# A change to a kernel

A Trainium2 kernel in raw Bass. Each change is traced through the code before it is run; then its result is given, and at the end why.

## The inputs

The reference program's inputs, by name, type and shape:

~~~text
x: float32 [32, 128, 128]
ctx_768: float32 [32, 128, 96]
L0_xattn_ln1_g: float32 [128]
L0_xattn_ln1_b: float32 [128]
L0_xattn_Wq1: float32 [128, 1024]
L0_xattn_Wk1: float32 [128, 1024]
L0_xattn_Wv1: float32 [128, 1024]
L0_xattn_Wo1: float32 [1024, 128]
L0_xattn_bo1: float32 [128]
L0_xattn_ln2_g: float32 [128]
L0_xattn_ln2_b: float32 [128]
L0_xattn_Wq2: float32 [128, 1024]
L0_xattn_Wk2: float32 [96, 1024]
L0_xattn_Wv2: float32 [96, 1024]
L0_xattn_Wo2: float32 [1024, 128]
L0_xattn_bo2: float32 [128]
L0_xattn_ln3_g: float32 [128]
L0_xattn_ln3_b: float32 [128]
L0_xattn_Wp: float32 [128, 1024]
L0_xattn_bp: float32 [1024]
L0_xattn_Wf2: float32 [512, 128]
L0_xattn_bf2: float32 [128]
L1_xattn_Wq: float32 [128, 128]
L1_xattn_bq: float32 [128]
L1_xattn_Wk: float32 [96, 128]
L1_xattn_bk: float32 [128]
L1_xattn_Wv: float32 [96, 128]
L1_xattn_bv: float32 [128]
L1_xattn_Wo: float32 [128, 128]
L1_xattn_bo: float32 [128]
L1_xattn_ln_g: float32 [128]
L1_xattn_ln_b: float32 [128]
L1_xattn_W1: float32 [128, 512]
L1_xattn_b1: float32 [512]
L1_xattn_W2: float32 [512, 128]
L1_xattn_b2: float32 [128]
L2_xattn_Wq: float32 [128, 1024]
L2_xattn_Wk: float32 [96, 1024]
L2_xattn_Wv: float32 [96, 1024]
L2_xattn_Wo: float32 [1024, 128]
L2_xattn_bo: float32 [128]
L2_xattn_gamma: float32 [128]
L2_xattn_beta: float32 [128]
L3_xattn_Wq: float32 [128, 128]
L3_xattn_Wk: float32 [128, 96]
L3_xattn_Wv: float32 [128, 96]
L3_xattn_Wo: float32 [128, 128]
L3_xattn_bo: float32 [128]
~~~

## The kernel

This version passes the check below. Parts that the changes do not touch are left out, as marked.

~~~python
from contextlib import ExitStack
from dataclasses import dataclass
import concourse.bass as bass
from concourse import mybir
FP32 = mybir.dt.float32
ALU = mybir.AluOpType
ACT = mybir.ActivationFunctionType
AX = mybir.AxisListType
BATCHES, TOKENS, DIM = 32, 128, 128
CTX = 96
HEADS = 16
WIDE = 64
NARROW = DIM // HEADS
# ... lines 14 to 55 left out
        for _, _, engine in order:
            self.per_step[engine] += 1
        self.engine = {name: engine for fills in (order, *other_orders.values()) for name, _, engine in fills}
# ... lines 59 to 74 left out
        engine, base = self.at_fill[n]
# ... lines 76 to 79 left out
        self.nth, self.fill, self.at_fill, self.engine = {}, {}, [], {}
        seen = {"act": 0, "dve": 0}
        for name, b, engine in fills:
# ... lines 83 to 94 left out
def pipeline(engine, step, first, last, steady_first, steady_last, before_loop=lambda: None):
# ... lines 96 to 105 left out
def keep_clock(nc, to, ident, count):
    for _ in range(count):
        nc.tensor.matmul(to, ident[:, :], ident[:, :], start=True, stop=True)
def build(nc, a, out):
    ctx = ExitStack()
    with ctx:
        def sb(name, shape):
            return ctx.enter_context(nc.sbuf_tensor(name, shape, FP32))
        def sem(name):
            return ctx.enter_context(nc.semaphore(name))
        x = sb("x", [TOKENS, BATCHES, DIM])
        ctxT = sb("ctxT", [CTX + 1, BATCHES, TOKENS])
        ident = sb("ident", [128, 128])
# ... lines 119 to 170 left out
        with nc.Block() as block:
# ... lines 172 to 178 left out
            def _(pool):
                nc.gpsimd.memset(ident[:, :], 0.0).then_inc(consts_ready, 1)
                pool.wait_ge(consts_ready, 1)
                nc.gpsimd.affine_select(out=ident[:, :], in_=ident[:, :], compare_op=ALU.not_equal, fill=1.0,
# ... lines 183 to 240 left out
        def set_masks(pool):
# ... lines 242 to 252 left out
            nc.gpsimd.tensor_tensor(quad_mask[:, :], head_mask[:, 0:4], head_mask[:, 4:8],
                                    ALU.add).then_inc(mask_ready, 1)
            pool.wait_ge(mask_ready, steps + 1)
        ALL = 16
        with nc.sbuf_tensor("ctx_rows", [TOKENS, BATCHES, CTX], FP32) as ctx_rows:
            with nc.allow_non_contiguous_dma(reason="a few hundred bias elements, once"):
# ... lines 259 to 271 left out
                wide_attention(nc, "L0", [first, second], x,
                               {0: (loaded["x_first"], ALL), 2: (loaded["x_early"], ALL), "rest": (loaded["x"], ALL)},
                               ctxT, ident, minus_half, eps, setup, later_loads)
# ... lines 275 to 283 left out
        feed_forward(nc, "L0ff", x, x, wp, wf2, bp, bias["L0ff"], norm["ln3"], ident, minus_half, eps, gated=True,
                     waits=[(loaded["L0ff"], loads["L0ff"])])
        with nc.sbuf_tensor("y", [TOKENS, BATCHES, DIM], FP32) as y:
            text = Layer("L1", W["L1", "q"], W["L1", "k"], W["L1", "v"], W["L1", "o"], bias["L1"],
                         scale=NARROW ** -0.5, kv_rows=CTX + 1, q_bias=bq)
            text_attention(nc, text, x, y, ctxT, ident, quad_mask, [(loaded["L1"], loads["L1"])],
                           first_context_blocks)
            feed_forward(nc, "L1ff", x, y, w1, w2, b1, bias["L1ff"], norm["L1_ln"], ident, minus_half, eps, gated=False,
# ... lines 292 to 296 left out
        wide_and_narrow(nc, wide, narrow, x, ctxT, ctx_blocks, ident, minus_half, eps, quad_mask,
# ... lines 298 to 306 left out
def wide_attention(nc, name, layers, x, x_loaded, ctxT, ident, minus_half, eps, setup, sync_program):
# ... lines 308 to 327 left out
    GROUP = 4
# ... lines 329 to 337 left out
    with ExitStack() as ctx:
        def sb(tile, shape):
            return ctx.enter_context(nc.sbuf_tensor(f"{name}_{tile}", shape, FP32))
        def sem(signal):
            return ctx.enter_context(nc.semaphore(f"{name}_{signal}"))
# ... lines 343 to 376 left out
        exp_ready = [sem("exp_ready_0"), sem("exp_ready_1")]
# ... lines 378 to 397 left out
        def steps(engine, step, before_loop=lambda n: None):
# ... lines 399 to 452 left out
        def _(pe):
            keep_clock(nc, scores[:, 0, 0, 0, :], ident, START_COUNT)
# ... lines 455 to 461 left out
            def score(at, s):
# ... lines 463 to 465 left out
                if at.n >= 1:
                    if s == 0:
                        pe.wait_ge(exp_ready[0], at.times(2, 0))
# ... lines 469 to 525 left out
            def transpose_probs(at, s):
                pe.wait_ge(divided, at.times(2, s + 1))
                for n in (2 * s, 2 * s + 1):
                    to = start_fill(f"T{n}", at)
                    for i in range(GROUP):
                        last = nc.tensor.transpose(to[:, TOKENS * i:TOKENS * (i + 1)],
                                                   slot_probs(at, s)[:, GROUP * (n % 2) + i, :], ident[:, :])
                    filled_by(last, f"T{n}")
            def transpose_h(at):
                pe.wait_ge(rows_h_ready, at.times(1, 1))
                filled_by(nc.tensor.transpose(start_fill("hT", at)[:, 0:TOKENS], rows_h[:, :], ident[:, :]), "hT")
# ... lines 537 to 545 left out
            def turn_context(at, n):
# ... lines 547 to 549 left out
                for k in range(4):
                    last = nc.tensor.transpose(to[0:CTX, TOKENS * k:TOKENS * (k + 1)], setup.ctx_rows[:, 4 * n + k, :],
                                               ident[:, :])
                filled_by(last, f"ctx{n}")
            def turn_weights(at):
                await_all(pe, setup.weights_loaded)
                to = start_fill("weights", at)
                for n, (stored, _, cols) in enumerate(setup.weights):
                    last = nc.tensor.transpose(to[0:cols, DIM * n:DIM * (n + 1)], stored[:, 0:cols], ident[:, :])
# ... lines 559 to 588 left out
        def _(act):
# ... lines 590 to 592 left out
            def exponentiate_0(at, r):
# ... lines 594 to 604 left out
                done.then_inc(exp_ready[0], 1)
            def exponentiate_1(at):
                act.wait_ge(shifted, at.times(1, 1))
                nc.scalar.activation(slot_probs(at, 1), slot_probs(at, 1), ACT.Exp,
                                     scale=layer_of(at).scale).then_inc(exp_ready[1], 1)
# ... lines 610 to 654 left out
        def _(dve):
# ... lines 656 to 663 left out
            def normalise(at):
# ... lines 665 to 669 left out
                nc.vector.tensor_scalar(rows_h[:, :], x[:, batch(at), :], moments[:, p, 0:1], rstd[:, p, :],
                                        ALU.subtract, ALU.mult).then_inc(rows_h_ready, 1)
# ... lines 672 to 677 left out
            def negate_maxima(at):
                if at.n >= 1:
                    dve.wait_ge(exp_ready[0], at.times(2, 0))
                nc.vector.tensor_scalar(neg_max[:, :], row_max[:, 0, :], -layer_of(at).scale, None,
                                        ALU.mult).then_inc(neg_max_ready, 1)
# ... lines 683 to 686 left out
            def add_up(at):
                dve.wait_ge(exp_ready[1], at.times(1, 1))
                nc.vector.tensor_reduce(sums[:, :, 1, :], slot_probs(at, 1).rearrange("p (r i) k -> p r i k", r=2),
                                        AX.X, ALU.add).then_inc(sum_ready, 1)
            def invert(at, s):
                if s == 0:
                    dve.wait_ge(exp_ready[0], at.times(2, 2))
# ... lines 694 to 706 left out
            def turned_h(at):
# ... lines 708 to 711 left out
                nc.vector.tensor_scalar(hT[:, at.n // 2 % 2, at.n % 2, :], bank("hT", at)[:, 0:TOKENS],
                                        norm[0][:, :], norm[1][:, :], ALU.mult, ALU.add).then_inc(emptied["dve"], 1)
            def finish(at):
                await_filled(dve, "Wo", at)
                dve.wait_ge(x_bias_ready, at.times(1, 1))
                nc.vector.tensor_tensor(x[:, batch(at), :], bank("Wo", at)[:, 0:DIM], x_bias[:, at.n % 2, :],
                                        ALU.add).then_inc(emptied["dve"], 1)
# ... lines 719 to 744 left out
                if here(t, 1) and (t.i is not None or (t.n + 1, 1) not in by_pe):
                    turn_squares(t.plus(1), 1)
                if here(t, 2):
                    invert(t.plus(2), 0)
                if here(t, 6):
                    normalise(t.plus(6))
                if here(t, 7):
                    statistics(t.plus(7))
                if here(t, 2):
                    add_up(t.plus(2))
                    invert(t.plus(2), 1)
                if here(t, 2) and (t.i is not None or (t.n + 2, 0) not in by_pe):
                    turn_squares(t.plus(2), 0)
            def before_loop(n):
                if n == 0:
                    dve.wait_ge(*x_loaded["rest"])
            steps(dve, step, before_loop)
        @block.gpsimd
        def _(pool):
            def inverse_deviation(at):
                p = at.n % 2
                pool.wait_ge(moments_ready, at.times(1, 1))
                if at.n >= 2:
                    pool.wait_ge(rows_h_ready, at.times(1, -1))
                nc.gpsimd.tensor_tensor(var_eps[:, p, :], moments[:, p, 1:2], eps[:, :], ALU.add).then_inc(var_ready, 1)
                pool.wait_ge(var_ready, at.times(1, 1))
                nc.gpsimd.tensor_tensor(rstd[:, p, :], var_eps[:, p, :], minus_half[:, :],
                                        ALU.pow).then_inc(rstd_ready, 1)
            def add_bias(at):
                if starts_layer(at):
                    await_all(pool, layer_of(at).rest_loaded)
                if at.n >= 2:
                    await_emptied(pool, "Wo", at.plus(-2))
                nc.gpsimd.tensor_tensor(x_bias[:, at.n % 2, :], x[:, batch(at), :], layer_of(at).bias[:, :],
                                        ALU.add).then_inc(x_bias_ready, 1)
            def stage_context(at):
                if at.i is None and batch(at) % 4 == 0:
                    n = batch(at) // 4
                    await_emptied(pool, f"ctx{n}", At(min(t for t in turns if n in turns[t])))
                if contexts_before[at.n // BATCHES] + at.n % BATCHES >= 4 or at.i is not None:
                    await_filled(pool, "v1", at.plus(-4))
                nc.gpsimd.tensor_copy(cT[:, at.n // 2 % 2, at.n % 2, :], ctxT[0:CTX, batch(at), :]).then_inc(cT_ready, 1)
            def divide(at, s):
                pool.wait_ge(inverted[s], at.times(1, 1))
                to = slot_probs(at, s).rearrange("p (r i) k -> p r i k", r=2)
                nc.gpsimd.tensor_tensor(to, to, inv_sum[:, :, s, :].unsqueeze(3)
                                        .to_broadcast([TOKENS, 2, GROUP, TOKENS]), ALU.mult).then_inc(divided, 1)
            def step(t):
                if here(t, 5) and layer_of(t.plus(5)).from_context:
                    stage_context(t.plus(5))
                if here(t, 1):
                    add_bias(t.plus(1))
                if here(t, 2):
                    divide(t.plus(2), 0)
                if here(t, 7):
                    inverse_deviation(t.plus(7))
                if here(t, 2):
                    divide(t.plus(2), 1)
                if t.i is None and t.n - min(turns) in range(4):
                    pool.wait_ge(divided, t.plus(2).times(2, 2))
                    setup.set_ones_row(pool, t.n - min(turns))
                if t.n == max(turns):
                    setup.set_masks(pool)
            def before_loop(n):
                if n == 1:
                    await_emptied(pool, "ctx7", At(max(turns)))
            steps(pool, step, before_loop)
def text_attention(nc, N, x, dst, ctxT, ident, quad_mask, waits, sync_program):
    GROUP = 4
    QUAD = DIM // 4
    SKEW = 48
    SPAN = 2 * NARROW
    PAIRS = HEADS // 2
    S_BANKS = T_BANKS = 3
    T_ORDER = (2, 3, 0, 1)
    BY_DVE = 3
    STEPS = range(-5, BATCHES + 3)
    def real(b):
        return 0 <= b < BATCHES
    def numbered(parts):
# ... lines 825 to 831 stand in the diff
        def sem(name):
            return ctx.enter_context(nc.semaphore(f"{N.name}_{name}"))
        hoT = sb("hoT", [128, 2, 2, TOKENS])
        qk = sb("qk", [128, 2, 2, TOKENS])
        q_part = sb("q_part", [128, 4, 2, TOKENS])
        k_apart = sb("k_apart", [128, 4, GROUP, TOKENS])
        maxima = sb("maxima", [TOKENS, 2, 4, GROUP, NARROW])
        exps = sb("exps", [TOKENS, 2, HEADS, TOKENS])
        v = sb("v", [TOKENS, 2, PAIRS, 2, SKEW])
        weighed = sb("weighed", [128, 2, TOKENS])
        inverse = sb("inverse", [TOKENS, HEADS, 1])
        rows_o = sb("rows_o", [TOKENS, HEADS, NARROW])
        half_mask = sb("half_mask", [128, 2])
        half_bias = sb("half_bias", [128, 2])
        table_loader = sb("table_loader", [TOKENS, 1])
        s_banks = ctx.enter_context(nc.psum_tensor(f"{N.name}_s_banks", [TOKENS, S_BANKS, GROUP, TOKENS], FP32))
        t_banks = ctx.enter_context(nc.psum_tensor(f"{N.name}_t_banks", [TOKENS, T_BANKS, GROUP, TOKENS], FP32))
        a_bank = ctx.enter_context(nc.psum_tensor(f"{N.name}_a_bank", [128, GROUP, TOKENS], FP32))
        b_bank = ctx.enter_context(nc.psum_tensor(f"{N.name}_b_bank", [128, GROUP, TOKENS], FP32))
        masks_ready = sem("masks_ready")
# ... lines 852 to 857 stand in the diff
        inverted = sem("inverted")
        block = ctx.enter_context(nc.Block())
        def s_bank(b, g):
            return s_banks[:, (4 * b + g) % S_BANKS, :, :]
        def t_nth(b, g):
            return 4 * b + T_ORDER.index(g)
        def t_bank(b, g):
            return t_banks[:, t_nth(b, g) % T_BANKS, :, :]
        @block.sync
        def _(sp):
            sync_program(sp)
        @block.tensor
        def _(pe):
            keep_clock(nc, s_banks[:, 0, 0, :], ident, START_COUNT)
            for semaphore, value in waits:
                pe.wait_ge(semaphore, value)
            def scores_for_max(b, g, h):
                part = slice(QUAD * g, QUAD * (g + 1))
                if h == 0:
                    if g == 0:
                        if b < 2:
                            keep_clock(nc, t_banks[:, T_BANKS - 1, 0, :], ident, 3)
                        pe.wait_ge(parts_ready, b + 1)
                    if 4 * b + g >= S_BANKS:
                        pe.wait_ge(max_ready, 4 * b + g + 1 - S_BANKS)
                last = nc.tensor.matmul(s_bank(b, g)[:, 2 * (1 - h):2 * (1 - h) + 2, :],
                                        q_part[part, b % 4, h, :], k_apart[part, b % 4, 2 * h:2 * h + 2, :],
                                        start=True, stop=True, tile_position=(QUAD * g, 0))
                if h == 1:
                    last.then_inc(s_full, 1)
# ... lines 888 to 894 stand in the diff
                                        q_part[part, b % 4, j // 2, :],
                                        start=True, stop=True, tile_position=(QUAD * g, 0))
                if j == GROUP - 1:
                    last.then_inc(t_full, 1)
            def both_scores(t, s_groups, t_groups):
                for h in range(2):
                    if real(t + 2):
                        for g in s_groups:
                            scores_for_max(t + 2, g, h)
                    if real(t):
                        for j in (2 * h, 2 * h + 1):
                            for g in t_groups:
                                scores_less_max(t, g, j)
# ... lines 908 to 917 stand in the diff
                pe.wait_ge(a_empty, nth_a["PV", t] - 1)
                for half in range(2):
                    for e in range(2):
                        for c in range(4):
                            pair = 4 * half + c
                            last = nc.tensor.matmul(a_bank[QUAD * c:QUAD * (c + 1), half, :],
                                                    v[:, b % 2, pair, :, :].rearrange("p e k -> p (e k)")
                                                    [:, QUAD * e:QUAD * (e + 1)],
                                                    exps[:, b % 2, 2 * pair + e, :],
                                                    start=e == 0, stop=e == 1, tile_position=(0, QUAD * c))
                last.then_inc(a_full, 1)
            def turn(t):
                if t < 0:
                    keep_clock(nc, t_banks[:, T_BANKS - 1, 0, :], ident, 2)
                if nth_a["turn", t] > 1:
                    pe.wait_ge(a_empty, nth_a["turn", t] - 1)
                if real(t + 5):
                    last = nc.tensor.transpose(a_bank[:, 0, :], x[:, t + 5, :], ident[:, :])
                if real(t - 2):
                    pe.wait_ge(b_empty, nth_b["D", t - 1])
                    last = nc.tensor.transpose(a_bank[:, 1, :], rows_o[:, :, :].rearrange("p h d -> p (h d)"),
# ... lines 939 to 945 stand in the diff
                                            start=True, stop=True)
                if real(t - 1):
                    pe.wait_ge(a_empty, nth_a["PV", t])
                    for half in range(2):
                        last = nc.tensor.transpose(b_bank[:, half, :], weighed[:, half, :], ident[:, :])
                last.then_inc(b_full, 1)
            def project(t):
                if t < 0:
                    keep_clock(nc, t_banks[:, T_BANKS - 1, 0, :], ident, 2)
                pe.wait_ge(a_empty, nth_a["qkv", t] - 1)
                if real(t + 4):
                    nc.tensor.matmul(a_bank[:, 0, :], N.wq[:, :], hoT[:, (t - 1) % 2, 0, :], start=True, stop=True)
                    last = nc.tensor.matmul(a_bank[:, 1, :], N.wk[0:N.kv_rows, :], ctxT[0:N.kv_rows, t + 4, :],
                                            start=True, stop=True)
                if real(t + 1):
                    last = nc.tensor.matmul(a_bank[:, 2, :], ctxT[0:N.kv_rows, t + 1, :], N.wv[0:N.kv_rows, :],
                                            start=True, stop=True)
# ... lines 963 to 973 stand in the diff
                    turn_back_and_out(t)
                if ("qkv", t) in nth_a:
                    project(t)
        @block.scalar
        def _(act):
            nc.scalar.activation(table_loader[:, :], ident[:, 0:1], ACT.Exp)
            def exponentiate(b, g):
                act.wait_ge(t_full, t_nth(b, g) + 1)
                nc.scalar.activation(exps[:, b % 2, GROUP * g:GROUP * (g + 1), :].rearrange("p h q -> p (h q)"),
                                     t_bank(b, g).rearrange("p j q -> p (j q)"), ACT.Exp,
                                     scale=N.scale).then_inc(exp_ready, 1)
            def weighed_out(t):
                act.wait_ge(a_full, nth_a["PV", t])
                nc.scalar.activation(weighed[:, :, :].rearrange("p b q -> p (b q)"),
                                     a_bank[:, 0:2, :].rearrange("p b q -> p (b q)"), ACT.Copy).then_inc(a_empty, 1)
            def turned(t):
                act.wait_ge(a_full, nth_a["turn", t])
                low, high = (0 if real(t + 5) else 1), (2 if real(t - 2) else 1)
                nc.scalar.activation(hoT[:, t % 2, low:high, :].rearrange("p a q -> p (a q)"),
                                     a_bank[:, low:high, :].rearrange("p a q -> p (a q)"),
                                     ACT.Copy).then_inc(a_empty, 1)
            def projected(t):
                act.wait_ge(a_full, nth_a["qkv", t])
                if real(t + 1):
                    if t + 1 == 0:
                        act.wait_ge(cleared, 3)
                    done = nc.scalar.activation(v[:, (t + 1) % 2, :, :, 0:NARROW],
                                                a_bank[:, 2, :].rearrange("p (c e d) -> p c e d", e=2, d=NARROW),
                                                ACT.Copy)
                if real(t + 4):
                    if t + 4 >= 2:
                        act.wait_ge(parts_ready, t + 4 - 1)
                    done = nc.scalar.activation(qk[:, t % 2, :, :].rearrange("p a q -> p (a q)"),
                                                a_bank[:, 0:2, :].rearrange("p a q -> p (a q)"), ACT.Copy)
                done.then_inc(a_empty, 1)
            for t in STEPS:
                if real(t):
                    exponentiate(t, 2)
                    exponentiate(t, 3)
                if ("PV", t) in nth_a:
                    weighed_out(t)
                if ("turn", t) in nth_a:
                    turned(t)
                if real(t):
                    exponentiate(t, 0)
                    exponentiate(t, 1)
                if ("qkv", t) in nth_a:
                    projected(t)
        @block.vector
        def _(dve):
            for semaphore, value in waits:
                dve.wait_ge(semaphore, value)
            nc.vector.memset(maxima[:, :, :, :, :], 0.0).then_inc(cleared, 1)
            nc.vector.memset(v[:, :, :, :, :], 0.0).then_inc(cleared, 1)
            dve.wait_ge(cleared, 2)
            nc.vector.memset(v[:, :, :, :, NARROW:NARROW + 1], 1.0).then_inc(cleared, 1)
            def set_first_parts(b):
                dve.wait_ge(a_empty, nth_a["qkv", b - 4])
                if b == 0:
                    dve.wait_ge(masks_ready, 3)
                for j in range(GROUP):
                    other = (j + 2) % GROUP
                    nc.vector.tensor_scalar(k_apart[:, b, j, :], qk[:, b % 2, 1, :], quad_mask[:, j:j + 1],
                                            quad_mask[:, other:other + 1], ALU.mult, ALU.add)
                for n in range(2):
                    done = nc.vector.tensor_scalar(q_part[:, b, n, :], qk[:, b % 2, 0, :], half_mask[:, n:n + 1],
                                                   half_bias[:, n:n + 1], ALU.mult, ALU.add)
                done.then_inc(parts_ready, 1)
            def find_maxima(b, g):
                dve.wait_ge(s_full, 4 * b + g + 1)
                nc.vector.tensor_reduce(maxima[:, b % 2, g, :, 0:1].rearrange("p j d -> p (j d)"), s_bank(b, g),
# ... lines 1045 to 1056 stand in the diff
                    rows = b_bank[:, 0:2, :].rearrange("p b (h c) -> p (b h) c", c=SPAN)
                    nc.vector.reciprocal(inverse[:, :, :], rows[:, :, NARROW:NARROW + 1]).then_inc(inverted, 1)
                if real(t - 3):
                    done = nc.vector.tensor_tensor(dst[:, t - 3, :], b_bank[:, 2, :], N.bias[:, :], ALU.add)
                if real(t - 1):
                    dve.wait_ge(inverted, t)
                    done = nc.vector.tensor_tensor(rows_o[:, :, :], rows[:, :, 0:NARROW],
                                                   inverse[:, :, :].to_broadcast([TOKENS, HEADS, NARROW]), ALU.mult)
                done.then_inc(b_empty, 1)
# ... lines 1066 to 1075 stand in the diff
                if real(t + 2):
                    find_maxima(t + 2, 3)
                if 0 <= t + 4 < BY_DVE:
                    set_first_parts(t + 4)
        @block.gpsimd
        def _(pool):
            for semaphore, value in waits:
                pool.wait_ge(semaphore, value)
            for n in range(2):
                nc.gpsimd.tensor_tensor(half_mask[:, n:n + 1], quad_mask[:, 2 * n:2 * n + 1],
                                        quad_mask[:, 2 * n + 1:2 * n + 2], ALU.add).then_inc(masks_ready, 1)
            pool.wait_ge(masks_ready, 2)
            nc.gpsimd.tensor_tensor(half_bias[:, :], half_mask[:, :], N.q_bias[:, :].to_broadcast([128, 2]),
                                    ALU.mult).then_inc(masks_ready, 1)
            pool.wait_ge(masks_ready, 3)
            def set_parts(b):
                pool.wait_ge(a_empty, nth_a["qkv", b - 4])
                if b >= 4:
                    pool.wait_ge(t_full, 4 * (b - 4) + 4)
                for j in range(GROUP):
                    other = (j + 2) % GROUP
                    nc.gpsimd.tensor_scalar(k_apart[:, b % 4, j, :], qk[:, b % 2, 1, :], quad_mask[:, j:j + 1],
                                            quad_mask[:, other:other + 1], ALU.mult, ALU.add)
                if b == BY_DVE:
                    pool.wait_ge(parts_ready, BY_DVE)
                for n in range(2):
                    done = nc.gpsimd.tensor_scalar(q_part[:, b % 4, n, :], qk[:, b % 2, 0, :], half_mask[:, n:n + 1],
                                                   half_bias[:, n:n + 1], ALU.mult, ALU.add)
                done.then_inc(parts_ready, 1)
            for b in range(BY_DVE, BATCHES):
                set_parts(b)
def wide_and_narrow(nc, W, N, x, ctxT, ctx_blocks, ident, minus_half, eps, quad_mask, waits, store):
    QUARTERS = range(4)
    order = [("w.PV0", -1, "act"), ("w.PV1", -1, "act"), ("n.PV", -4, "act"), ("w.q0", 2, "act"), ("w.Wo", -1, "dve"),
             ("n.D", -4, "dve"), ("w.kv0", 0, "act"), ("w.kv1", 0, "dve"), ("w.kv2", 0, "act"), ("w.kv3", 0, "act"),
             ("n.hT", -1, "act"), ("n.oT", -4, "act"), ("w.hT", 3, "dve"), ("w.q1", 2, "act"), ("n.qk", -1, "act"),
             ("n.v", -3, "act"), ("n.Wo", -4, "dve"), ("n.mT", -2, "dve")]
    first, last = 0, BATCHES + 3
    DVE_NORMALISES = 3
    kv = [(f"w.kv{g}", "dve" if g == 1 else "act") for g in QUARTERS]
    filled_before = [*((name, -2, engine) for name, engine in kv), ("w.hT", 0, "dve"), ("w.hT", 1, "dve"),
                     ("w.q0", 0, "act"), ("w.q1", 0, "act"), ("w.q0", 1, "act"), ("w.q1", 1, "act"),
                     ("w.hT", 2, "dve"), *((name, -1, engine) for name, engine in kv)]
    LAST_WIDE = BATCHES - 1
    turned_by_pe = [(f"w.T{n}", -1, "act") for n in range(4)]
    SQUARE = 32
    SQUARES = TOKENS // SQUARE
    LANDED = 16 * SQUARES
    def real(b):
        return 0 <= b < BATCHES
    def makes_keys_values(t):
        return real(t) or real(t + 1) if t % 2 else real(t + 2)
    def keys_made(b):
        return b // 2 * 2 - 2
    def values_made(b):
        return (b + 1) // 2 * 2 - 1
    ring = Fills(filled_before + [(name, t + lag, engine) for t in range(first, last + 1)
                                  for name, lag, engine in (turned_by_pe if t == LAST_WIDE + 1 else []) + order
                                  if (makes_keys_values(t) if name.startswith("w.kv") else 0 <= t + lag < BATCHES)])
    chunks = INNER // 128
    half_rows = 64
    GROUP = 4
    PAIR = 2 * TOKENS
    QUAD = DIM // 4
    SKEW = 48
    SPAN = 2 * NARROW
    PAIRS = HEADS // 2
    T_ORDER = (2, 3, 0, 1)
    with ExitStack() as ctx:
        def sb(name, shape):
            return ctx.enter_context(nc.sbuf_tensor(f"{W.name}{N.name}_{name}", shape, FP32))
        def sem(name):
            return ctx.enter_context(nc.semaphore(f"{W.name}{N.name}_{name}"))
        w_rows_h = sb("w_rows_h", [TOKENS, DIM])
        w_hT = sb("w_hT", [DIM, 2, TOKENS])
        w_qT = sb("w_qT", [128, 2, chunks, TOKENS])
        w_kT = sb("w_kT", [128, 2, chunks, TOKENS])
        w_v = sb("w_v", [TOKENS, 2, INNER])
        w_oT = sb("w_oT", [128, chunks, TOKENS])
        w_probs = sb("w_probs", [TOKENS, 2, 2, SLOT_HEADS, TOKENS])
# ... lines 1156 to 1180 left out
        half_mask = sb("half_mask", [128, 2])
# ... lines 1182 to 1230 left out
        def t_bank(b, g):
            return scores[:, 0 if b == BATCHES - 1 and g < 2 else 1, g % 2, :, :]
        @block.tensor
        def _(pe):
# ... lines 1235 to 1243 left out
            def hold_clock(name, b, count):
                if b > LAST_WIDE - 3:
                    keep_clock(nc, start_fill(name, b)[:, 0:TOKENS], ident, count)
# ... lines 1247 to 1282 left out
            def n_score_less_max(b, g, j):
                part = slice(QUAD * g, QUAD * (g + 1))
                if j == 0:
                    await_emptied(pe, "n.mT", b)
# ... lines 1287 to 1294 left out
                last = nc.tensor.matmul(t_bank(b, g)[:, j, :], n_k_apart[part, b % 2, j, :],
# ... lines 1296 to 1358 left out
            def w_transpose_probs(b, s):
                pe.wait_ge(w_divided[s], b + 1)
                for n in (2 * s, 2 * s + 1):
                    to = start_fill(f"w.T{n}", b)
                    for i in range(GROUP):
                        last = nc.tensor.transpose(to[:, TOKENS * i:TOKENS * (i + 1)],
                                                   w_slot(b, s)[:, GROUP * (n % 2) + i, :], ident[:, :])
# ... lines 1366 to 1375 left out
            def w_transpose_h(b):
                pe.wait_ge(w_rows_h_ready, b + 1)
                filled_by(nc.tensor.transpose(start_fill("w.hT", b)[:, 0:TOKENS], w_rows_h[:, :],
                                              ident[:, :]), "w.hT")
            def n_transpose_maxima(b):
                if b == LAST_WIDE:
                    hold_clock("n.mT", b, 5)
                pe.wait_ge(n_max_ready, 4 * b + 4)
                filled_by(nc.tensor.transpose(start_fill("n.mT", b)[:, 0:TOKENS],
                                              n_maxima[:, b % 2, :, :, :].rearrange("p g j d -> p (g j d)"),
                                              ident[:, :]), "n.mT")
# ... lines 1387 to 1402 left out
            def n_turn_back(b):
                if b == LAST_WIDE:
                    hold_clock("n.D", b, 2)
                await_emptied(pe, "n.PV", b)
                to = start_fill("n.D", b)
                for half in range(2):
                    last = nc.tensor.transpose(to[:, TOKENS * half:TOKENS * (half + 1)], n_weighed[:, half, :],
                                               ident[:, :])
                filled_by(last, "n.D")
            def n_transpose_h(b):
                await_emptied(pe, "w.Wo", b)
                filled_by(nc.tensor.transpose(start_fill("n.hT", b)[:, 0:TOKENS], x[:, b, :], ident[:, :]), "n.hT")
            def n_transpose_o(b):
                hold_clock("n.oT", b, 3)
                await_emptied(pe, "n.D", b)
                filled_by(nc.tensor.transpose(start_fill("n.oT", b)[:, 0:TOKENS],
                                              n_rows_o[:, :, :].rearrange("p h d -> p (h d)"), ident[:, :]), "n.oT")
# ... lines 1420 to 1445 left out
            for t in range(first, last + 1):
# ... lines 1447 to 1463 left out
                if t == LAST_WIDE + 2:
                    hold_clock("n.D", t - 4, 4)
                if t == LAST_WIDE + 3:
                    hold_clock("n.D", t - 4, 2)
# ... lines 1468 to 1498 left out
        def _(act):
# ... lines 1500 to 1520 left out
            def n_exponentiate(b, g):
                act.wait_ge(n_t_full, 4 * b + T_ORDER.index(g) + 1)
                nc.scalar.activation(n_exps[:, b % 2, GROUP * g:GROUP * (g + 1), :].rearrange("p h q -> p (h q)"),
                                     t_bank(b, g).rearrange("p j q -> p (j q)"), ACT.Exp,
# ... lines 1525 to 1593 left out
        def _(dve):
# ... lines 1595 to 1606 left out
            def w_normalise(b):
# ... lines 1608 to 1611 left out
                nc.vector.tensor_scalar(w_rows_h[:, :], x[:, b, :], moments[:, b % 2, 0:1], rstd[:, b % 2, :],
                                        ALU.subtract, ALU.mult).then_inc(w_rows_h_ready, 1)
# ... lines 1614 to 1617 left out
            def w_negate_maxima(b):
                if b >= 1:
                    dve.wait_ge(w_exp_ready[0], 2 * b)
                nc.vector.tensor_scalar(w_neg_max[:, :], w_row_max[:, 0, :], -W.scale, None,
                                        ALU.mult).then_inc(w_neg_max_ready, 1)
# ... lines 1623 to 1626 left out
            def w_add_up(b):
                dve.wait_ge(w_exp_ready[1], b + 1)
                nc.vector.tensor_reduce(w_sums[:, :, 1, :], w_slot(b, 1).rearrange("p (r i) k -> p r i k", r=2),
                                        AX.X, ALU.add).then_inc(w_sum_ready, 1)
# ... lines 1631 to 1646 left out
            def w_finish(b):
                await_filled(dve, "w.Wo", b)
                dve.wait_ge(w_x_bias_ready, b + 1)
                nc.vector.scalar_tensor_tensor(x[:, b, :], bank("w.Wo", b)[:, 0:DIM], W.out_scale,
                                               w_x_bias[:, b % 2, :], ALU.mult, ALU.add).then_inc(emptied["dve"], 1)
# ... lines 1652 to 1654 left out
            def w_turned_h(b):
                await_filled(dve, "w.hT", b)
                nc.vector.tensor_scalar(w_hT[:, b % 2, :], bank("w.hT", b)[:, 0:TOKENS],
                                        W.norm[0][:, :], W.norm[1][:, :], ALU.mult, ALU.add).then_inc(emptied["dve"], 1)
# ... lines 1659 to 1662 left out
            def n_append_maxima(b):
                await_filled(dve, "n.mT", b)
                turned = bank("n.mT", b)[:, 0:TOKENS]
                nc.vector.scalar_tensor_tensor(n_q_part[:, b % 2, 0, :], turned, half_mask[:, 1:2],
                                               n_q_part[:, b % 2, 0, :], ALU.mult, ALU.add)
                nc.vector.scalar_tensor_tensor(n_q_part[:, b % 2, 1, :], turned, half_mask[:, 0:1],
                                               n_q_part[:, b % 2, 1, :], ALU.mult, ALU.add).then_inc(emptied["dve"], 1)
            def n_set_last_parts():
# ... lines 1671 to 1674 left out
                for j in range(GROUP):
                    other = (j + 2) % GROUP
                    nc.vector.tensor_scalar(n_k_apart[:, b % 2, j, :], n_qk[:, b % 2, 1, :], quad_mask[:, j:j + 1],
                                            quad_mask[:, other:other + 1], ALU.mult, ALU.add)
                for n in range(2):
                    done = nc.vector.tensor_scalar(n_q_part[:, b % 2, n, :], n_qk[:, b % 2, 0, :],
                                                   half_mask[:, n:n + 1], no_bias[:, :], ALU.mult, ALU.add)
                done.then_inc(n_parts_ready, 1)
            def n_divide(b):
                await_filled(dve, "n.D", b)
                rows = bank("n.D", b)[:, 0:2 * TOKENS].rearrange("p (h c) -> p h c", c=SPAN)
                nc.vector.reciprocal(n_inverse[:, :, :], rows[:, :, NARROW:NARROW + 1]).then_inc(n_inverted, 1)
                dve.wait_ge(n_inverted, b + 1)
                nc.vector.tensor_tensor(n_rows_o[:, :, :], rows[:, :, 0:NARROW],
                                        n_inverse[:, :, :].to_broadcast([TOKENS, HEADS, NARROW]),
                                        ALU.mult).then_inc(emptied["dve"], 1)
            def n_finish(b):
                await_filled(dve, "n.Wo", b)
                dve.wait_ge(n_x_bias_ready, b + 1)
                nc.vector.tensor_tensor(x[:, b, :], bank("n.Wo", b)[:, 0:DIM], n_x_bias[:, b % 2, :],
                                        ALU.add).then_inc(emptied["dve"], 1)
# ... lines 1696 to 1758 left out
        def _(pool):
            for semaphore, value in waits:
                pool.wait_ge(semaphore, value)
            def w_inverse_deviation(b):
# ... lines 1763 to 1766 left out
                nc.gpsimd.tensor_tensor(var_eps[:, p, :], moments[:, p, 1:2], eps[:, :], ALU.add).then_inc(var_ready, 1)
# ... lines 1768 to 1770 left out
            def w_normalise(b):
# ... lines 1772 to 1774 left out
                nc.gpsimd.tensor_scalar(w_rows_h[:, :], x[:, b, :], moments[:, b % 2, 0:1], rstd[:, b % 2, :],
                                        ALU.subtract, ALU.mult).then_inc(w_rows_h_ready, 1)
            def w_add_bias(b):
                if b >= 2:
                    await_emptied(pool, "w.Wo", b - 2)
                nc.gpsimd.tensor_tensor(w_x_bias[:, b % 2, :], x[:, b, :], W.bias[:, :],
                                        ALU.add).then_inc(w_x_bias_ready, 1)
            def w_divide(b, s):
                pool.wait_ge(w_inverted[s], b + 1)
                to = w_slot(b, s).rearrange("p (r i) k -> p r i k", r=2)
                nc.gpsimd.tensor_tensor(to, to, w_inv_sum[:, :, s, :].unsqueeze(3)
                                        .to_broadcast([TOKENS, 2, GROUP, TOKENS]), ALU.mult).then_inc(w_divided[s], 1)
            def n_add_bias(b):
# ... lines 1788 to 1790 left out
                nc.gpsimd.tensor_tensor(n_x_bias[:, b % 2, :], x[:, b, :], N.bias[:, :],
                                        ALU.add).then_inc(n_x_bias_ready, 1)
            def n_set_parts(b):
# ... lines 1794 to 1796 left out
                for j in range(GROUP):
                    other = (j + 2) % GROUP
                    nc.gpsimd.tensor_scalar(n_k_apart[:, b % 2, j, :], n_qk[:, b % 2, 1, :], quad_mask[:, j:j + 1],
                                            quad_mask[:, other:other + 1], ALU.mult, ALU.add)
                for n in range(2):
                    done = nc.gpsimd.tensor_scalar(n_q_part[:, b % 2, n, :], n_qk[:, b % 2, 0, :],
                                                   half_mask[:, n:n + 1], no_bias[:, :], ALU.mult, ALU.add)
# ... lines 1804 to 1807 left out
            for n in range(2):
                nc.gpsimd.tensor_tensor(half_mask[:, n:n + 1], quad_mask[:, 2 * n:2 * n + 1],
                                        quad_mask[:, 2 * n + 1:2 * n + 2], ALU.add).then_inc(masks_ready, 1)
# ... lines 1811 to 1884 left out
def feed_forward(nc, layer, x, src, w_in, w_out, b_in, bias_out, norm, ident, minus_half, eps, *, gated, waits):
# ... lines 1886 to 1893 left out
    with ExitStack() as ctx:
        def sb(name, shape):
            return ctx.enter_context(nc.sbuf_tensor(f"{layer}_{name}", shape, FP32))
        def sem(name):
            return ctx.enter_context(nc.semaphore(f"{layer}_{name}"))
# ... lines 1899 to 1938 left out
        def _(pe):
            keep_clock(nc, gate_banks[:, 0, 0:128], ident, START_COUNT)
            for semaphore, value in waits:
                pe.wait_ge(semaphore, value)
            def transpose_rows(at):
# ... lines 1944 to 1946 left out
                for k in range(SIZE):
                    last = nc.tensor.transpose(turn_bank[:, 128 * k:128 * (k + 1)], rows_h[:, k, :],
                                               ident[:, :])
# ... lines 1950 to 2009 left out
        def _(dve):
# ... lines 2011 to 2022 left out
            def normalise(at):
# ... lines 2024 to 2027 left out
                for k in range(SIZE):
                    nc.vector.tensor_scalar(rows_h[:, k, :], src[:, at.times(SIZE, k), :],
                                            moments[:, at.n % 2, k, 0:1], rstd[:, at.n % 2, k:k + 1],
                                            ALU.subtract, ALU.mult).then_inc(rows_ready, 1)
            def scale_turned(at):
                dve.wait_ge(turned, at.times(1, 1))
                nc.vector.tensor_scalar(hT[:, at.n % 2, :], turn_bank[:, 0:SIZE * TOKENS],
                                        norm[0][:, :], norm[1][:, :],
                                        ALU.mult, ALU.add).then_inc(hT_ready, 1)
            def gate(at):
                for c in range(CHUNKS):
                    dve.wait_ge(value_full, at.times(CHUNKS, c + 1))
                    dve.wait_ge(gelu_ready, at.times(CHUNKS, c + 1))
                    nc.vector.scalar_tensor_tensor(hidden[:, at.n % 2, c, :], value_bank(c),
                                                   b_in[:, c:c + 1], gelu[:, c, :], ALU.add,
                                                   ALU.mult).then_inc(hidden_ready, 1)
            def finish(at):
                dve.wait_ge(out_full, at.times(1, 1))
                dve.wait_ge(base_ready, at.times(SIZE, SIZE))
                nc.vector.tensor_tensor(x[:, bass.ds(at.times(SIZE), SIZE), :],
                                        out_bank[:, 0:SIZE * DIM].rearrange("p (k d) -> p k d", k=SIZE),
                                        base[:, at.n % 2, :, :], ALU.add).then_inc(out_added, 1)
# ... lines 2050 to 2066 left out
        def _(pool):
            for semaphore, value in waits:
                pool.wait_ge(semaphore, value)
            def inverse_deviation(at):
# ... lines 2071 to 2074 left out
                nc.gpsimd.tensor_tensor(var_eps[:, p, :], moments[:, p, :, 1],
                                        eps[:, :].to_broadcast([TOKENS, SIZE]), ALU.add).then_inc(var_ready, 1)
# ... lines 2077 to 2079 left out
            def residual(at):
                if at.n >= 2:
                    pool.wait_ge(out_added, at.times(1, -1))
                for k in range(SIZE):
                    row = base[:, at.n % 2, k, :]
                    if add_src:
                        nc.gpsimd.tensor_tensor(row, x[:, at.times(SIZE, k), :], src[:, at.times(SIZE, k), :],
                                                ALU.add).then_inc(base_sum, 1)
                        pool.wait_ge(base_sum, at.times(SIZE, k + 1))
                        nc.gpsimd.tensor_tensor(row, row, bias_out[:, :], ALU.add).then_inc(base_ready, 1)
                    else:
                        nc.gpsimd.tensor_tensor(row, x[:, at.times(SIZE, k), :], bias_out[:, :],
                                                ALU.add).then_inc(base_ready, 1)
# ... lines 2093 to 2114 left out
~~~

## The check

Each version is built for the chip and then run in the instruction-level simulator with its race detector on. The run must end, and the outputs must be finite and agree with the reference within bounds. A version can fail by a data race, a semaphore race, a deadlock, NaN or inf, wrong values, a read of memory that it has not written, or a refusal by the build. The simulator fills memory that was never written with NaN and refuses most reads of bytes that still belong to an earlier tile.

## Change 1, to the kernel above

~~~diff
--- before.py
+++ after.py
@@ -825,7 +825,7 @@
         return {name_t: n + 1 for n, name_t in enumerate(
             (name, t) for t in STEPS for name, lags in parts if any(real(t + lag) for lag in lags))}
     nth_a = numbered((("PV", (-1,)), ("turn", (5, -2)), ("qkv", (4, 1))))
-    nth_b = numbered((("mT", (1,)), ("D", (-1, -3))))
+    nth_b = numbered((("D", (-1, -3)),))
     with ExitStack() as ctx:
         def sb(name, shape):
             return ctx.enter_context(nc.sbuf_tensor(f"{N.name}_{name}", shape, FP32))
@@ -852,6 +852,7 @@
         cleared = sem("cleared")
         a_full, a_empty = sem("a_full"), sem("a_empty")
         b_full, b_empty = sem("b_full"), sem("b_empty")
+        maxima_turned, maxima_appended = sem("maxima_turned"), sem("maxima_appended")
         s_full, max_ready = sem("s_full"), sem("max_ready")
         t_full, exp_ready = sem("t_full"), sem("exp_ready")
         parts_ready = sem("parts_ready")
@@ -888,7 +889,7 @@
             def scores_less_max(b, g, j):
                 part = slice(QUAD * g, QUAD * (g + 1))
                 if j == 0:
-                    pe.wait_ge(b_empty, nth_b["mT", b - 1])
+                    pe.wait_ge(maxima_appended, b + 1)
                     if t_nth(b, g) >= T_BANKS:
                         pe.wait_ge(exp_ready, t_nth(b, g) + 1 - T_BANKS)
                 last = nc.tensor.matmul(t_bank(b, g)[:, j, :], k_apart[part, b % 4, j, :],
@@ -908,10 +909,10 @@
             def turn_maxima(t):
                 b = t + 1
                 pe.wait_ge(max_ready, 4 * b + 4)
-                if nth_b["mT", t] > 1:
-                    pe.wait_ge(b_empty, nth_b["mT", t] - 1)
-                nc.tensor.transpose(b_bank[:, 0, :], maxima[:, b % 2, :, :, :].rearrange("p g j d -> p (g j d)"),
-                                    ident[:, :]).then_inc(b_full, 1)
+                if t_nth(b, 2) >= T_BANKS:
+                    pe.wait_ge(exp_ready, t_nth(b, 2) + 1 - T_BANKS)
+                nc.tensor.transpose(t_bank(b, 2)[:, 0, :], maxima[:, b % 2, :, :, :].rearrange("p g j d -> p (g j d)"),
+                                    ident[:, :]).then_inc(maxima_turned, 1)
             def weigh(t):
                 b = t - 1
                 pe.wait_ge(exp_ready, 4 * b + 4)
@@ -939,7 +940,8 @@
                                                ident[:, :])
                 last.then_inc(a_full, 1)
             def turn_back_and_out(t):
-                pe.wait_ge(b_empty, nth_b["D", t] - 1)
+                if nth_b["D", t] > 1:
+                    pe.wait_ge(b_empty, nth_b["D", t] - 1)
                 if real(t - 3):
                     pe.wait_ge(a_empty, nth_a["turn", t - 1])
                     last = nc.tensor.matmul(b_bank[:, 2, :], hoT[:, (t - 1) % 2, 1, :], N.wo[:, :],
@@ -963,11 +965,11 @@
                 last.then_inc(a_full, 1)
             for t in STEPS:
                 both_scores(t, (0, 1), (2, 3))
-                if ("mT", t) in nth_b:
-                    turn_maxima(t)
                 if ("PV", t) in nth_a:
                     weigh(t)
                 both_scores(t, (2, 3), (0, 1))
+                if real(t + 1):
+                    turn_maxima(t)
                 if ("turn", t) in nth_a:
                     turn(t)
                 if ("D", t) in nth_b:
@@ -1045,12 +1047,12 @@
                                         AX.X, ALU.max, negate=True).then_inc(max_ready, 1)
             def append_maxima(t):
                 b = t + 1
-                dve.wait_ge(b_full, nth_b["mT", t])
+                dve.wait_ge(maxima_turned, b + 1)
                 dve.wait_ge(s_full, 4 * b + 4)
-                nc.vector.scalar_tensor_tensor(q_part[:, b % 4, 0, :], b_bank[:, 0, :], half_mask[:, 1:2],
+                nc.vector.scalar_tensor_tensor(q_part[:, b % 4, 0, :], t_bank(b, 2)[:, 0, :], half_mask[:, 1:2],
                                                q_part[:, b % 4, 0, :], ALU.mult, ALU.add)
-                nc.vector.scalar_tensor_tensor(q_part[:, b % 4, 1, :], b_bank[:, 0, :], half_mask[:, 0:1],
-                                               q_part[:, b % 4, 1, :], ALU.mult, ALU.add).then_inc(b_empty, 1)
+                nc.vector.scalar_tensor_tensor(q_part[:, b % 4, 1, :], t_bank(b, 2)[:, 0, :], half_mask[:, 0:1],
+                                               q_part[:, b % 4, 1, :], ALU.mult, ALU.add).then_inc(maxima_appended, 1)
             def divide_and_finish(t):
                 dve.wait_ge(b_full, nth_b["D", t])
                 if real(t - 1):
@@ -1066,10 +1068,10 @@
             for t in STEPS:
                 if real(t + 2):
                     find_maxima(t + 2, 0)
-                if ("mT", t) in nth_b:
+                    find_maxima(t + 2, 1)
+                if real(t + 1):
                     append_maxima(t)
                 if real(t + 2):
-                    find_maxima(t + 2, 1)
                     find_maxima(t + 2, 2)
                 if ("D", t) in nth_b:
                     divide_and_finish(t)
~~~

### Trace

1. The diff, in order.
   - `nth_b` numbers only "D", so `b_full`/`b_empty` count D fills alone.
   - New semaphores `maxima_turned` and `maxima_appended`.
   - `scores_less_max` waits `maxima_appended` b+1 in place of `b_empty`.
   - `turn_maxima` writes `t_bank(b, 2)[:, 0, :]` in place of `b_bank[:, 0, :]`, waits on `exp_ready`, and increments `maxima_turned`.
   - `turn_back_and_out` guards its `b_empty` wait with `> 1`.
   - PE order: `turn_maxima` moves after the second `both_scores`.
   - `append_maxima` waits `maxima_turned`, reads the T bank and increments `maxima_appended`.
   - DVE order: `find_maxima(t + 2, 1)` moves before `append_maxima`.

2. Numbering of D. `real(t - 1)` or `real(t - 3)` holds for t = 1..34, so `nth_b["D", t]` = t, from 1 to 34. `(("D", (-1, -3)),)` keeps its trailing comma and unpacks as name, lags. The first D has no wait; t = 2 waits `b_empty` 1; t = 34 waits 33. `turn` waits `b_empty` at `nth_b["D", t - 1]` for t = 2..33, with keys 1..32 present. DVE waits `b_full` t. The only increments left on these two semaphores are the one in `turn_back_and_out` and the one in `divide_and_finish`. No "mT" lookup remains in `text_attention`; "n.mT" belongs to the other function's ring. Counts agree.

3. Which bank does the transpose take? `t_nth(b, 2)` = 4b, since `T_ORDER.index(2)` is 0, so the bank is 4b % 3. Trip b=0 (t=-1): bank 0. Trip b=1 (t=0): bank 1. Trip b=2 (t=1): bank 2. Trip b=31 (t=30): 124 % 3 = 1. The last user of the bank is nth 4b-3, that is, group 3 of batch b-1. The wait is `exp_ready` 4b+1-3 = 4b-2, which ACT reaches on finishing nth 4b-3, as its order is g = 2, 3, 0, 1. For b=1 it waits 2, for b=31 it waits 122. For b=0 there is no earlier exponent. At that moment nth 4b-2 and 4b-1 of batch b-1 sit in the other two banks, so neither ACT reads nor unread scores are overwritten.

4. Does anything write that bank before DVE has read it? The next fill of bank 4b % 3 is `scores_less_max(b, 2, 0)` in step t+1, behind `pe.wait_ge(maxima_appended, b + 1)`. DVE increments that on the second of the two reads. The Trainium skill says ScalarE and VectorE queues are strict FIFO, and both reads belong to that one queue. Group 3 waits for the same value. The other candidate is `keep_clock` into `t_banks[:, T_BANKS - 1, 0, :]`, bank 2, in `scores_for_max` for b < 2 (t=-2, -1) and in `turn`/`project` for t < 0. The only transposed maxima alive then are batch 0's, in bank 0. Batch 2, the first to use bank 2, comes at t=1, when no `keep_clock` runs. Closed.

5. Do two engines meet in one bank? The skill's PSUM page makes same-bank, same-quadrant access by two engines a collision. Bank 4b % 3 passes from ACT (exponent 4b-3) by `exp_ready` to PE (transpose), by `maxima_turned` b+1 to DVE, by `maxima_appended` b+1 to PE (scores), by `t_full` 4b+1 to ACT. Each hand-over has a wait. PE's full-array transpose and the later row-tiled matmuls in the same bank are separated by the DVE round trip, so row tiles do not overlap it. The scores use `start=True` over the slots that they fill, so stale transposed data in slot 0 is overwritten.

6. Does the count of `maxima_turned` and `maxima_appended` fit? PE turns for t = -1..30, b = 0..31: counts 1..32. DVE appends under the same `real(t + 1)` and waits b+1. `scores_less_max(31)` waits 32, the last increment. One engine increments each, in order. `t_full` gains no increment, so ACT's and Pool's waits keep their meaning.

7. Can the new order deadlock? Take step t on PE. Group 0/1 scores of t+2 need `max_ready` 4t+6 and 4t+7, that is, find(t+1, 1) and find(t+1, 2) of DVE step t-1. find(t+1, 2) follows append(t-1), which needs `turn_maxima(t-1)`, earlier in PE order. `scores_less_max(t, 2)` needs append(t-1), likewise earlier. Second group: g=2 needs 4t+8, find(t+1, 3), behind `divide_and_finish(t-1)`, fed by PE step t-1. g=3 needs 4t+9, find(t+2, 0), the first DVE act of step t, fed by the first `both_scores`.

8. Then `turn_maxima(t)`: `max_ready` 4t+8 is already met, and `exp_ready` 4t+2 needs exponentiate(t, 2) and (t, 3), which open ACT's step t and are fed by the first `both_scores`. DVE's find(t+2, 1), now before the append, needs `s_full` 4t+10, also incremented in the first `both_scores`. First trip with finds, t=-2: finds for batch 0, no append. t=-1: scores(1, 3) waits 5, given by find(1, 0) in DVE step -1. t=30: no finds, append(30) needs turn(30), whose 128 maxima finished in step 29. t=31 needs append(30). No cycle.

9. Were other orderings carried by the removed waits? `maxima[b % 2]`: DVE rewrites the slot for b+2 in step t+1, after append(t) waited for the transpose. `q_part`: append still waits `s_full` 4b+4; Pool rewrites the slot after `t_full` 4b+4, which follows the append; scores read after `maxima_appended`. `rows_o`: PE reads in `turn(t)` before D(t) increments `b_full`, and DVE rewrites after that; the skill's TensorE page has matmuls completing in program order. `weighed` and `hoT`: ACT rewrites them after a later `a_full`, issued behind D. `b_bank`: D waits for the previous D's `b_empty`, so only D-to-D alternation remains.

10. Legality. The transpose output is FP32 [128, 128] in PSUM, as before, and DVE still has one PSUM tensor input. No space is added, only two semaphores. The printed lines cannot total the semaphores, yet nothing shows them near the limit.

11. Weighing. No fault stands. The riskiest new access is the transpose into `t_bank(b, 2)[:, 0, :]`, a bank shared with ACT. It is closed in front by `pe.wait_ge(exp_ready, t_nth(b, 2) + 1 - T_BANKS)` and behind by `pe.wait_ge(maxima_appended, b + 1)`. The forecast is a pass.

Verdict before the run: it passes the check (chance of passing: 92 in 100).

### Result

The version passed the check. It also gave the right result on a Trainium2 chip.

## Why change 1 passed

A near version failed with a data race:

~~~text
PsumBankConflict: PSUM bank conflict (core 0): DVE READ(L1_b_bank) and the earlier PE WRITE(L1_b_bank) both use PSUM bank 7, partitions 0-31, and nothing orders them: the earlier instruction is PE instruction #3770 and engine DVE is only synchronized with PE instructions through #3767.
Prior Instruction I-6911 :  PE Matmult out=[dt.float32@L1_b_bank_set+128:[[512, 128], [1, 128]]] in=[dt.float32@ident_set:[[128, 128], [1, 128]], dt.float32@L1_weighed_set+128:[[256, 128], [1, 128]]] start_tensor_calc=True stop_tensor_calc=True is_transpose=True tile_size=(128, 128) tile_position=(0, 0)  update:S[L1_b_full]++1
[cut]
~~~

From that version to this one (the hunks that bear on the fault; 3 others are left out):

~~~diff
--- before.py
+++ after.py
@@ -826,5 +826,5 @@
             (name, t) for t in STEPS for name, lags in parts if any(real(t + lag) for lag in lags))}
     nth_a = numbered((("PV", (-1,)), ("turn", (5, -2)), ("qkv", (4, 1))))
-    nth_b = numbered((("mT", (1,)), ("D", (-1, -3))))
+    nth_b = numbered((("D", (-1, -3)),))
     with ExitStack() as ctx:
         def sb(name, shape):
@@ -889,5 +890,5 @@
                 part = slice(QUAD * g, QUAD * (g + 1))
                 if j == 0:
-                    pe.wait_ge(b_empty, nth_b["mT", b - 1])
+                    pe.wait_ge(maxima_appended, b + 1)
                     if t_nth(b, g) >= T_BANKS:
                         pe.wait_ge(exp_ready, t_nth(b, g) + 1 - T_BANKS)
@@ -909,8 +910,8 @@
                 b = t + 1
                 pe.wait_ge(max_ready, 4 * b + 4)
-                if ("mT", t - 1) in nth_b:
-                    pe.wait_ge(b_empty, nth_b["mT", t - 1])
-                nc.tensor.transpose(b_bank[:, 3, :], maxima[:, b % 2, :, :, :].rearrange("p g j d -> p (g j d)"),
-                                    ident[:, :]).then_inc(b_full, 1)
+                if t_nth(b, 2) >= T_BANKS:
+                    pe.wait_ge(exp_ready, t_nth(b, 2) + 1 - T_BANKS)
+                nc.tensor.transpose(t_bank(b, 2)[:, 0, :], maxima[:, b % 2, :, :, :].rearrange("p g j d -> p (g j d)"),
+                                    ident[:, :]).then_inc(maxima_turned, 1)
             def weigh(t):
                 b = t - 1
@@ -940,6 +941,6 @@
                 last.then_inc(a_full, 1)
             def turn_back_and_out(t):
-                if ("D", t - 1) in nth_b:
-                    pe.wait_ge(b_empty, nth_b["D", t - 1])
+                if nth_b["D", t] > 1:
+                    pe.wait_ge(b_empty, nth_b["D", t] - 1)
                 if real(t - 3):
                     pe.wait_ge(a_empty, nth_a["turn", t - 1])
@@ -1047,10 +1048,10 @@
             def append_maxima(t):
                 b = t + 1
-                dve.wait_ge(b_full, nth_b["mT", t])
+                dve.wait_ge(maxima_turned, b + 1)
                 dve.wait_ge(s_full, 4 * b + 4)
-                nc.vector.scalar_tensor_tensor(q_part[:, b % 4, 0, :], b_bank[:, 3, :], half_mask[:, 1:2],
+                nc.vector.scalar_tensor_tensor(q_part[:, b % 4, 0, :], t_bank(b, 2)[:, 0, :], half_mask[:, 1:2],
                                                q_part[:, b % 4, 0, :], ALU.mult, ALU.add)
-                nc.vector.scalar_tensor_tensor(q_part[:, b % 4, 1, :], b_bank[:, 3, :], half_mask[:, 0:1],
-                                               q_part[:, b % 4, 1, :], ALU.mult, ALU.add).then_inc(b_empty, 1)
+                nc.vector.scalar_tensor_tensor(q_part[:, b % 4, 1, :], t_bank(b, 2)[:, 0, :], half_mask[:, 0:1],
+                                               q_part[:, b % 4, 1, :], ALU.mult, ALU.add).then_inc(maxima_appended, 1)
             def divide_and_finish(t):
                 dve.wait_ge(b_full, nth_b["D", t])
~~~

The easiest place to break was PSUM sharing of the turned maxima.

In the near version they took `b_bank[:, 3, :]`, beside the D fills in slots 0 to 2 of the same bank. There `turn_back_and_out` waited for `nth_b["D", t - 1]` only, and at t=1, the first D, for no `b_empty` at all, so PE could start D(t) soon after `turn_maxima(t)` while DVE was still reading slot 3. The message shows PE's second `weighed` transpose (#3770) unordered with a DVE read in bank 7, DVE being synchronized only through #3767. Its printed part does not name the DVE instruction, but only `append_maxima` and `divide_and_finish` read `b_bank`, and the second waits on `b_full` for its own D; so it is `append_maxima`, and #3767 is likely the maxima transpose. If `turn` follows `turn_maxima` there as in the passing version (the near version's loop is not printed), at t=1 that transpose, one in `turn` and two in D span exactly #3767 to #3770.

The rule comes from the message and the PSUM page: two engines in one bank and quadrant need an order, even at different columns.

In the passing version `b_bank` holds D alone, alternating through `nth_b["D", t] - 1`. The maxima sit in `t_bank(b, 2)`, kept by `pe.wait_ge(exp_ready, t_nth(b, 2) + 1 - T_BANKS)` before and `pe.wait_ge(maxima_appended, b + 1)` after. The starting kernel shared `b_bank` safely because mT and D each waited for the emptying of the fill before it, of either kind.

The trace in hindsight. Steps 3 to 5 decided it: bank 4b % 3, the wait 4b-2 for `exp_ready`, and the hand-over from ACT to PE to DVE and back to PE. Recounted, batch 31 takes bank 1 and waits 122, and the 34 D fills run from t=1 to t=34. Step 9, "only D-to-D alternation remains", is the point where the near version fails. Step 10 left the semaphore total open, since the printed lines cannot give it; the passing build settles that doubt.

To carry over. When a tile moves between PSUM banks, check for every fill of either bank that its wait covers the last reader of any column there, not only the last fill of the same kind.
